# A change to a kernel

A Trainium2 kernel in raw Bass. Each change is traced through the code before it is run; then its result is given, and at the end why.

## The inputs

The reference program's inputs, by name, type and shape:

~~~text
x: float32 [8, 256, 256]
ctx_1024: float32 [8, 256, 256]
fside_Bx1xSxS2_0: float32 [8, 1, 256, 256]
L0_attn_in_proj_w: float32 [256, 1288]
L0_attn_conv_weight: float32 [768, 1, 4]
L0_attn_conv_bias: float32 [768]
L0_attn_dt_bias: float32 [8]
L0_attn_A_log: float32 [8]
L0_attn_D_param: float32 [8]
L0_attn_norm_weight: float32 [512]
L0_attn_out_proj_w: float32 [512, 256]
L0_xattn_Wq: float32 [1024, 256]
L0_xattn_Wk: float32 [1024, 256]
L0_xattn_Wv: float32 [1024, 256]
L0_xattn_Wo: float32 [256, 1024]
L0_ffn_g1: float32 [256]
L0_ffn_g2: float32 [256]
L0_ffn_wq: float32 [256, 256]
L0_ffn_wk: float32 [256, 64]
L0_ffn_wv: float32 [256, 64]
L0_ffn_wo: float32 [256, 256]
L0_ffn_gate: float32 [256, 4]
L0_ffn_w1: float32 [4, 256, 768]
L0_ffn_w2: float32 [4, 768, 256]
L0_ffn_w3: float32 [4, 256, 768]
~~~

## The kernel

This version passes the check below. Parts that the changes do not touch are left out, as marked.

~~~python
from contextlib import ExitStack
import numpy as np
import concourse.bass as bass
from concourse import mybir
F32 = mybir.dt.float32
I32 = mybir.dt.int32
FR = mybir.dt.float32r
ALU = mybir.AluOpType
ACT = mybir.ActivationFunctionType
AX_X = mybir.AxisListType.X
P = 128
B, S, D = 8, 256, 256
KD = D // P
TOK = B * S
GT = 4
NG = TOK // (P * GT)
GN = GT * P
QT = S // P
DI, NST, NH, HD, TAPS = 512, 128, 8, 64, 4
# ... lines 20 to 24 left out
XI = XH * XD
ET = XI // P
# ... lines 27 to 33 stand in the diff
HT = HID // P
NEG = -1e30
C_ID, C_UPTO, C_AFTER, C_CAUSAL, C_ROW, C_LOW = 0, 128, 256, 384, 640, 644
# ... lines 37 to 39 left out
NT = TOK // P
SLOTS = 2 * NT + NE - 1
SW = SLOTS + SLOTS % 2
def constants():
    c = np.zeros((P, C_ALL), np.float32)
    i = np.arange(P)
    c[:, C_ID:C_ID + P] = np.eye(P)
# ... lines 47 to 53 stand in the diff
    c[:, C_TOK:C_TOK + NT] = np.arange(NT)[None, :] * P + i[:, None]
    c[:, C_LEFT:C_LEFT + NT] = TOK - c[:, C_TOK:C_TOK + NT]
    return c
def rope_tables():
    inv = (1.0 / np.float32(10000.0) ** (np.arange(0, AD, 2, dtype=np.float32) / np.float32(AD))).astype(np.float32)
# ... lines 59 to 61 left out
def semaphores(nc, ctx, stage, names):
    return {n: ctx.enter_context(nc.semaphore(f"{stage}_{n}")) for n in names.split()}
# ... lines 64 to 66 left out
def split_matmul(pe, out, a, b, start, stop):
    (ah, al), (bh, bl) = a, b
    pe.matmul(out, ah, bl, start=start, stop=False)
    pe.matmul(out, al, bh, start=False, stop=False)
    return pe.matmul(out, ah, bh, start=False, stop=stop)
# ... lines 72 to 80 left out
    def link(self, ins):
        self.then(ins)
        self.sync()
# ... lines 84 to 90 left out
def root_seed(dve, ch, out, tmp):
    scaled, _, t = tmp
# ... lines 93 to 99 left out
    ch.link(dve.scalar_tensor_tensor(out=out, in0=q, scalar=-FIRST_TERM, in1=scaled, op0=ALU.add, op1=ALU.mult))
# ... lines 101 to 103 left out
    ch.link(dve.scalar_tensor_tensor(out=q, in0=q, scalar=1.0 / 0.375 ** 2, in1=t, op0=ALU.mult, op1=ALU.mult))
    ch.link(dve.scalar_tensor_tensor(out=p, in0=q, scalar=-10.0 / 3, in1=q, op0=ALU.add, op1=ALU.mult))
    ch.link(dve.scalar_tensor_tensor(out=out, in0=p, scalar=5.0, in1=out, op0=ALU.add, op1=ALU.mult))
# ... lines 107 to 126 left out
    for _ in range(n):
        pe.matmul(bank[:].rearrange("p (a b) -> p a b", b=P), K["identr"][:],
                  K["identr"][:].unsqueeze(1).to_broadcast([P, GN // P, P]), start=True, stop=True)
def part_high(act, out, psum, scale=None):
    if scale is None:
        return act.activation(out, psum, ACT.Copy)
    return act.activation(out, psum, ACT.Identity, scale=scale)
def part_low(dve, out, psum, high, scale=None):
    return dve.scalar_tensor_tensor(out=out, in0=psum, scalar=1.0 if scale is None else scale,
                                    in1=high.bitcast(F32), op0=ALU.mult, op1=ALU.subtract)
# ... lines 137 to 143 left out
def load_weights(nc, ctx, I, W, RAWS, K, XN, ps, stored):
# ... lines 145 to 147 left out
    for n in LATE:
        s[f"{n}_in"] = ctx.enter_context(nc.semaphore(f"w_{n}_in"))
    CONV, GATE = slice(DI, PROJ), slice(0, DI)
    with ExitStack() as own:
        st, mv, rstd, nt = (own.enter_context(nc.sbuf_tensor(f"w_{n}", shape, F32)) for n, shape in
# ... lines 153 to 158 left out
        def _(sp):
            sp.dma_start(XN[:], I["x"][0]).then_inc(s["x_in"], 16)
            sp.dma_start(raw[:, :, CONV], I["win"][:, :, CONV]).then_inc(s["win_conv_in"], 16)
# ... lines 162 to 168 stand in the diff
        def _(pe):
            pe.wait_ge(s["const_in"], 16)
            transposes_in(pe, xn, K["const"][:, C_ID:C_ID + P], ps, KD, s["x_normed"], s["x_turned"])
        @block.scalar
        def _(act):
            act.dma_start(K["const"][:], I["const"][:, 0:C_N]).then_inc(s["const_in"], 16)
            for n in ("rope", "taps", "tapb", "nw", "g1", "g2", "dtb", "alog", "dpar"):
                act.dma_start(K[n][:], I[n]).then_inc(s["small_in"], 16)
# ... lines 177 to 188 left out
        def _(dve):
# ... lines 190 to 206 left out
def project_values(pe, bank, n, context, W):
    t, half = n // 2, n % 2
    for k in range(KD):
        ins = split_matmul(pe, bank[:], [x[:, k, t * P:(t + 1) * P] for x in context],
                           [w[:, k, half * 512:(half + 1) * 512] for w in W["wv"]], k == 0, k == KD - 1)
# ... lines 212 to 220 left out
def project_dt(pe, bank, K, W):
    for k in range(KD):
        ins = split_matmul(pe, bank[0:NH, :], [w[:, k, PROJ - NH:PROJ] for w in W["win"]],
                           (K["uh"][:, k, :], K["ul"][:, k, :]), k == 0, k == KD - 1)
    return ins
def project_conv(pe, bank, n, K, W):
    w0 = DI + ORDER[n] * P
    for k in range(KD):
        ins = split_matmul(pe, bank[:], [w[:, k, w0:w0 + P] for w in W["win"]],
                           (K["uh"][:, k, :], K["ul"][:, k, :]), k == 0, k == KD - 1)
    return ins
def project_gate(pe, bank, t, K, W):
    for k in range(KD):
        ins = split_matmul(pe, bank[:], (K["uh"][:, k, t * P:(t + 1) * P], K["ul"][:, k, t * P:(t + 1) * P]),
                           [w[:, k, 0:DI] for w in W["win"]], k == 0, k == KD - 1)
    return ins
def stage_mamba(nc, ctx, g, I, W, RAWS, K, XN, XG, CX, ps, s, w, last):
    with ExitStack() as own:
        def sb(name, shape, dt=F32):
            return own.enter_context(nc.sbuf_tensor(f"a_{name}{g}", shape, dt))
# ... lines 241 to 262 left out
        ident = K["const"][:, C_ID:C_ID + P]
        upto, after = K["const"][:, C_UPTO:C_UPTO + P], K["const"][:, C_AFTER:C_AFTER + P]
        AHEAD = 2 if g else 0
# ... lines 266 to 462 left out
            def squares(t):
                act.wait_ge(s["y_gated"], t + 1)
                if t:
                    act.wait_ge(s["y_squares"], t)
                act.activation(sq, y[:, t % 2, :], ACT.Square, accum_out=ss[:, t:t + 1]).then_inc(s["y_squares"], 1)
# ... lines 468 to 609 left out
def stage_cross(nc, ctx, g, W, RAWS, K, XN, XG, CX, KL, ps, s, w, last):
    with ExitStack() as own:
        def sb(name, shape, dt=F32):
            return own.enter_context(nc.sbuf_tensor(f"b_{name}{g}", shape, dt))
# ... lines 614 to 624 left out
        AHEAD, PB = 3, 4
        pp = sb("pp", [P, PB, QT, S])
        nm, sums, rc = sb("nm", [P, PB, QT]), sb("sums", [P, PB, QT]), sb("rc", [P, PB, QT])
        pt = sb("pt", [P, 2, 2 * S])
        first_heads = sb("first_heads", [P, 2, ET // 2, GN], FR)
        PJ, S2, T2, O2 = (ps[0], ps[3]), ps[1:3], ps[4:6], ps[6:8]
        ident = K["const"][:, C_ID:C_ID + P]
        NU = ET * 2
        NHD = 2 * NU
        NV = GT * 2
        RB = [bank[:, i * D:(i + 1) * D] for bank in PJ for i in range(QT)]
# ... lines 636 to 682 left out
            def normalise(n):
                pool.wait_ge(s["sums_inverted"], n + 1)
                pool.tensor_tensor(pp[:, n % PB], pp[:, n % PB], rc[:, n % PB].unsqueeze(2).to_broadcast([P, QT, S]),
                                   ALU.mult).then_inc(s["probs_normalised"], 1)
# ... lines 687 to 711 left out
            def scores(n):
                u, hp = n // 2, n % 2
                j, b = u // 2, u % 2
                if b == 0 and hp == 0:
                    pe.wait_ge(MQ[j % 2], 32 * (j // 2 + 1))
                    pe.wait_ge(MK[j % 2], 64 * (j // 2 + 1))
                    pe.wait_ge(ML[j % 2], 64 * (j // 2 + 1))
                if n >= 2:
                    pe.wait_ge(s["scores_masked"], 2 * (n - 1))
                for qt in range(QT):
                    out = S2[n % 2][:, qt * S:(qt + 1) * S]
                    pe.matmul(out, qst[:, j % 2, hp, tokens(b, qt)], klst[j % 2][:, hp, b * S:(b + 1) * S],
                              start=True, stop=False)
                    ins = pe.matmul(out, qst[:, j % 2, hp, tokens(b, qt)], kst[:, j % 2, hp, b * S:(b + 1) * S],
                                    start=False, stop=True)
                ins.then_inc(s["scores_ready"], 1)
# ... lines 728 to 738 left out
            def values(u):
                j, b = u // 2, u % 2
                for hp in range(2):
                    pe.wait_ge(PT[hp], u + 1)
                if u >= 2:
                    pe.wait_ge(s["heads_low"], u - 1)
                for kt in range(QT):
                    for hp, rows in enumerate(own_rows):
                        ins = pe.matmul(O2[u % 2][rows, 0:S], va[:, b * QT + kt, 2 * j + hp, :],
                                        pt[:, hp, kt * S:(kt + 1) * S], start=kt == 0, stop=kt == QT - 1)
                ins.then_inc(s["values_ready"], 1)
# ... lines 750 to 799 left out
        def _(act):
# ... lines 801 to 806 left out
            def place(j, which):
                act.wait_ge(s["qk_projected"], projected(j, which))
                if which == 0:
                    if j >= 2:
                        act.wait_ge(s["scores_ready"], 4 * (j - 1))
                    for hp, r in enumerate(own_rows):
                        ins = act.activation(qst[r, j % 2, hp, :], bank_of(j, which)[r, :], ACT.Copy)
                    ins.then_inc(s["q_high"], 1)
                else:
                    if j:
                        act.wait_ge(MK[(j - 1) % 2], 64 * ((j - 1) // 2 + 1))
                        act.wait_ge(s["k_low"], j)
                    act.activation(kh[:], bank_of(j, which)[:], ACT.Copy).then_inc(s["k_high"], 1)
# ... lines 820 to 843 left out
            for n in range(2 * NU + 4):
                if n < NHD:
                    for qt in range(QT):
                        act.wait_ge(s["scores_masked"], 2 * n + qt + 1)
                        act.activation(pp[:, n % PB, qt, :], pp[:, n % PB, qt, :], ACT.Exp, bias=nm[:, n % PB, qt:qt + 1],
                                       scale=-1.0, accum_out=sums[:, n % PB, qt:qt + 1]).then_inc(s["probs_exp"], 1)
# ... lines 850 to 853 left out
                if n >= AHEAD and n - AHEAD < NHD and (n - AHEAD) % 2 == 0:
                    place_probs(n - AHEAD)
                if n >= 5 and n % 2 == 1:
                    high((n - 5) // 2)
# ... lines 858 to 864 stand in the diff
        def _(dve):
            ch = Chain(dve, s["chain"])
            def place_v(n):
                t, half, bank = n // 2, n % 2, ps[n % 4]
# ... lines 869 to 880 left out
            def invert(n):
                dve.wait_ge(s["probs_exp"], 2 * (n + 1))
                dve.reciprocal(rc[:, n % PB], sums[:, n % PB]).then_inc(s["sums_inverted"], 1)
            def place(n):
                dve.wait_ge(s["probs_turned"], n + 1)
                if n >= 2:
                    dve.wait_ge(s["values_ready"], n // 2)
                dve.tensor_copy(pt[:, 1, :], T2[1][:]).then_inc(s["probs_placed_by_vector"], 1)
# ... lines 889 to 930 left out
                dve.tensor_tensor(XG[:, t, :], XG[:, t, :], RB[t], ALU.add).then_inc(s["residual_added"], 1)
# ... lines 932 to 936 left out
def stage_attention(nc, ctx, g, I, W, K, XN, XG, RAW, rows_of, ps, s, weights_in, last):
    weights, at_rows, at_out = rows_of
    with ExitStack() as own:
# ... lines 940 to 949 stand in the diff
        nt, nt2, roots = sb("nt", [P, 3, GT]), sb("nt2", [P, 3, 2, GT]), sb("roots", [P, 2, GT])
        rstd, scale = roots[:, 0], roots[:, 1]
        mv = K["moments"]
        ln = sb("ln", [P, GT, D])
# ... lines 954 to 975 stand in the diff
        RB = (*SB, OB[0])
        NHD = 2 * AH
        PER = 2 * REP
        NEXT = (NHD - 10, NHD - 6)
        block = own.enter_context(nc.Block())
# ... lines 981 to 997 stand in the diff
        def _(sp):
            sp.dma_start(XN[:], I["x"][(g + 1) % NG]).then_inc(s["next_x_in"], 16)
            clear(sp, last)
# ... lines 1001 to 1007 left out
            sp.wait_ge(s["residual_added"], GT)
            sp.dma_start(at_out[g], XG[:]).then_inc(s["stored"], 16)
            sp.wait_ge(s["h_normed"], GT)
# ... lines 1011 to 1037 stand in the diff
            transposes_in(pe, xr, ident, TB, KD, s["y_normed"], s["y_turned"])
            keep_busy(pe, OB[1], K, 10)
            pe.wait_ge(s["y_low"], KD)
            for t in range(GT):
                for k in range(KD):
                    ins = split_matmul(pe, ps[t][:, 0:AQKV], (uh[:, k, t * P:(t + 1) * P], ul[:, k, t * P:(t + 1) * P]),
# ... lines 1044 to 1065 stand in the diff
                if i:
# ... lines 1067 to 1121 stand in the diff
                    for t in range(QT):
# ... lines 1123 to 1129 stand in the diff
            repeat_first(0)
            pe.wait_ge(s["v_copied"], 1)
            keep_busy(pe, BB, K, 6)
# ... lines 1133 to 1148 stand in the diff
                        pe.wait_ge(s["built_placed"], 3 * AKV - 3)
                        pe.wait_ge(s["next_normed"], GT)
                    else:
                        pe.wait_ge(s["next_low"], k)
# ... lines 1153 to 1179 stand in the diff
                project_conv(pe, RB[0], 1, K, W)
                project_gate(pe, RB[1], 0, K, W)
            else:
                keep_busy(pe, OB[1], K, 12)
            pe.wait_ge(s["h_normed"], GT)
            turn_half(1, xr, TB[0], s["h_turned"])
            if g < NG - 1:
                project_gate(pe, OB[0], 1, K, W).then_inc(s["next_projected"], 1)
                pe.wait_ge(s["next_projected"], 1)
        @block.scalar
        def _(act):
            for k in range(KD):
                act.wait_ge(s["y_turned"], k + 1)
# ... lines 1193 to 1272 stand in the diff
                act.wait_ge(s["h_turned"], hf + 1)
                for k in range(KD):
                    part_high(act, half(oh, hf)[:, k, :], turned(TB[1 - hf])[:, k, :], K["g2"][:, k:k + 1]).then_inc(s["h_high"], 1)
        @block.vector
        def _(dve):
# ... lines 1278 to 1296 left out
            for t in range(GT):
                dve.wait_ge(s["qkv_projected"], t + 1)
                src, a, b = halves(ps[t][:, 0:NR * AD]), halves(ra[:, t % 2]), halves(rb[:, t % 2])
                if t >= 2:
                    dve.wait_ge(s["qk_rotated"], t - 1)
                ch.then(dve.tensor_tensor(a, src, K["rope"][:, t % QT, 0, :].unsqueeze(1).unsqueeze(1)
                                          .to_broadcast([P, NR, 2, HALF]), ALU.mult))
# ... lines 1304 to 1337 stand in the diff
                        dve.wait_ge(s["next_x_in"], 16)
                    moments(dve, ch, XN[:, step, :], st[:, step, :], mvn[:, step, :])
                elif step == GT:
# ... lines 1341 to 1345 left out
                elif step == GT + 2:
                    root_last(dve, ch, rstn[:], tmp)
                else:
# ... lines 1349 to 1370 stand in the diff
                dve.tensor_tensor(ln[:, t, :], ln[:, t, :], RB[t][:, 0:D], ALU.add).then_inc(s["h_ready"], 1)
            def add_x(t):
                dve.wait_ge(s["h_ready"], t + 1)
                dve.tensor_tensor(XG[:, t, :], XG[:, t, :], ln[:, t, :], ALU.add).then_inc(s["residual_added"], 1)
            def norm(hf):
# ... lines 1376 to 1378 left out
                for t in range(hf * QT, (hf + 1) * QT):
                    dve.tensor_scalar(xr[:, t, :], ln[:, t, :], rs[:, t:t + 1], float(D) ** 0.5,
                                      ALU.mult, ALU.mult).then_inc(s["h_normed"], 1)
            def low(hf):
                dve.wait_ge(s["h_high"], (hf + 1) * KD)
                for k in range(KD):
                    part_low(dve, half(ol, hf)[:, k, :], turned(TB[1 - hf])[:, k, :], half(oh, hf)[:, k, :],
# ... lines 1386 to 1393 stand in the diff
            add(3)
            add_x(1)
# ... lines 1396 to 1401 left out
def stage_experts(nc, ctx, I, K, W, RAW, normed_rows, out, at_stage, ps, s, stored):
    with ExitStack() as own:
        def sb(name, shape, dt=F32):
            return own.enter_context(nc.sbuf_tensor("e_" + name, shape, dt))
# ... lines 1406 to 1433 left out
        ident = K["const"][:, C_ID:C_ID + P]
        upto, after = K["const"][:, C_UPTO:C_UPTO + P], K["const"][:, C_AFTER:C_AFTER + P]
        low_of = K["const"][:, C_LOW:C_LOW + NE * NE].rearrange("p (e j) -> p e j", e=NE)
        LG, SUMS, LIST = ps[7], ps[6], ps[5]
        UA, UB, UC, HT0, HT1, XB, DN = ps[0], ps[1], ps[2], ps[3], ps[4], ps[5], ps[6:8]
        END = HID - MID
        gathered = [s[f"gathered_{i}"] for i in range(3)]
        PIECES = [x for e in range(NE) for x in ((0, e, 0), (0, e, 1), (1, e, 0))]
# ... lines 1442 to 1728 left out
SEM_A = ("early_masked context_high context_low v_projected next_ctx next_mask x_times_dt decay_rates decay_sums decays_masked dt_projected dt_copied dt_turned "
         "conv_done conv_projected z_projected conv_silu x_turned small_bank_read chunk_scores "
         "decays_exp z_gated decay_sums_half scores_decayed y_product x_decayed state_part "
         "state_product y_gated y_low y_turned residual_added out_projected conv_begun minus_abs_dt "
         "exp_dt y_high y_squares chunk_decays_exp logits_ready logits_copied den_inverted rates_chain chain")
SEM_B = ("probs_placed_by_scalar probs_placed_by_vector q_moved_even q_moved_odd k_moved_even k_moved_odd "
         "k_low_moved_even k_low_moved_odd q_low k_high v_placed_by_scalar v_placed_by_vector v_projected k_low qk_projected "
# ... lines 1736 to 1745 stand in the diff
         "gathered_0 gathered_1 gathered_2 x_turned x_high x_low up_first up_last up_mid first_tanh last_tanh "
         "first_silu last_silu last_ready first_ready hidden_turned hidden_high hidden_low down_ready rows_scaled scattered")
def decoder_layer(nc, I, out):
    with ExitStack() as ctx:
        def sb(name, shape, dt=F32):
            return ctx.enter_context(nc.sbuf_tensor(name, shape, dt))
        ps = [ctx.enter_context(nc.psum_tensor(f"bank{i}", [P, 512], F32)) for i in range(8)]
        K = {"const": sb("const", [P, C_N]), "g2": sb("g2", [P, KD]), "logits": sb("logits", [P, NT, NE])}
# ... lines 1754 to 1760 left out
        with ExitStack() as attn:
            sA = semaphores(nc, attn, "a", SEM_A)
            sB = semaphores(nc, attn, "b", SEM_B)
            def sb(name, shape, dt=F32):
                return attn.enter_context(nc.sbuf_tensor(name, shape, dt))
            at_weights = nc.sbuf_base
            W = {"gate": gate}
            RAWS = {"gate": nc.alloc_sbuf_tensor_at("raw_gate", [P, KD, NE], F32, offset=at_gate_low)}
# ... lines 1769 to 1780 left out
            K["identr"] = sb("identr", [P, P], FR)
# ... lines 1782 to 1808 left out
    def rows(w):
        w = _np.asarray(w)
        return w.reshape(w.shape[0] // P, P, -1).transpose(1, 0, 2)
# ... lines 1812 to 1833 left out
    I = {n: nc.dram_tensor(f"in_{n}", a.shape, F32, kind="ExternalInput").ap()
                           for n, a in ((n, arrays[f"in_{n}"]) for n in laid)}
# ... lines 1836 to 1839 left out
~~~

## The check

Each version is built for the chip and then run in the instruction-level simulator with its race detector on. The run must end, and the outputs must be finite and agree with the reference within bounds. A version can fail by a data race, a semaphore race, a deadlock, NaN or inf, wrong values, a read of memory that it has not written, or a refusal by the build. The simulator fills memory that was never written with NaN and refuses most reads of bytes that still belong to an earlier tile.

## Change 1, to the kernel above

~~~diff
--- before.py
+++ after.py
@@ -27,7 +27,6 @@
 AH, AKV, AD = 16, 4, 16
 REP = AH // AKV
 AQKV = (AH + 2 * AKV) * AD
-AVW = AD + 1
 RMS_EPS = 1.1920928955078125e-07
 NE, HID = 4, 3 * D
 UP, MID = 2 * HID, 512
@@ -47,7 +46,7 @@
     c[:, C_UPTO:C_UPTO + P] = i[:, None] <= i[None, :]
     c[:, C_AFTER:C_AFTER + P] = i[:, None] > i[None, :]
     c[:, C_CAUSAL + P:C_CAUSAL + 2 * P] = np.where(i[None, :] > i[:, None], NEG, 0.0)
-    c[:, C_ROW:C_ROW + REP] = (i[:, None] % (REP * AD)) // AD == np.arange(REP)[None, :]
+    c[:, C_ROW:C_ROW + REP] = (i[:, None] % (REP * AD)) // (2 * AD) == np.arange(REP)[None, :]
     e = np.arange(NE)
     c[:, C_LOW:C_LOW + NE * NE] = (e[None, :] < e[:, None]).reshape(1, NE * NE)
     c[:, C_IOTA:C_IOTA + P] = i
@@ -162,7 +161,13 @@
             sp.dma_start(raw[:, :, GATE], I["win"][:, :, GATE]).then_inc(s["win_gate_in"], 16)
             sp.wait_ge(s["small_in"], 144)
             for n in LATE:
-                sp.dma_start(RAWS[n][:], I[n]).then_inc(s[f"{n}_in"], 16)
+                if n == "awo":
+                    for r in range(REP):
+                        for c in range(2):
+                            sp.dma_start(RAWS[n][(2 * r + c) * AD:(2 * r + c + 1) * AD],
+                                         I[n][(c * REP + r) * AD:(c * REP + r + 1) * AD]).then_inc(s["awo_in"], 16)
+                else:
+                    sp.dma_start(RAWS[n][:], I[n]).then_inc(s[f"{n}_in"], 16)
             sp.wait_ge(s["x_in"], 16)
             sp.sem_inc(stored, 32)
         @block.tensor
@@ -858,7 +863,7 @@
                 if n % 4 == 3 and n // 4 < len(SPLIT):
                     i = n // 4
                     name, k = SPLIT[i]
-                    act.wait_ge(w[f"{name}_in"], 16)
+                    act.wait_ge(w[f"{name}_in"], 32 * REP if name == "awo" else 16)
                     act.activation(piece_of(W[name][0], name, k, SIZE[name]), piece_of(RAWS[name], name, k, SIZE[name]),
                                    ACT.Copy).then_inc(w["cross_high"], 1)
         @block.vector
@@ -940,10 +945,9 @@
         def sb(name, shape, dt=F32):
             return own.enter_context(nc.sbuf_tensor(f"c_{name}{g}", shape, dt))
         if g < NG - 1:
-            qv = sb("qv", [P, 2, REP, GN], FR)
+            qv, kv = sb("qv", [P, 2, 2, GN], FR), sb("kv", [P, 2, 2, GN], FR)
         parts = sb("parts", [P, 2 * KD * GN], FR)
         xr = sb("xr", [P, GT, D])
-        qs = parts[:].rearrange("p (t g c d) -> p t g c d", t=GT, g=AKV, c=2)
         oh, ol = (x.rearrange("p (k n) -> p k n", k=KD) for x in (parts[:, 0:KD * GN], parts[:, KD * GN:2 * KD * GN]))
         K["h"] = oh, ol
         st, mvn, rstn = sb("st", [P, GT, 6]), sb("mvn", [P, GT, 2]), sb("rstn", [P, GT])
@@ -954,22 +958,22 @@
         sq, ss, rs = sb("sq", [P, D]), sb("ss", [P, GT]), sb("rs", [P, GT])
         uh, ul = K["uh"], K["ul"]
         NR, HALF = AH + AKV, AD // 2
-        ra, rb = sb("ra", [P, 2, NR * AD]), sb("rb", [P, 2, NR * AD])
         rot = sb("rot", [P, 2, NR * AD])
         ks = sb("ks", [P, GT, AKV, 2, AD], FR)
-        v = sb("v", [P, GT, AKV, AVW])
+        v = sb("v", [P, GT, AKV, 2 * AD])
         if g == NG - 1:
-            qv = sb("qv", [P, 2, REP, GN], FR)
-        kv = sb("kv", [P, 2, 2, GN], FR)
-        qb = rot[:].rearrange("p a b -> p (a b)")[:, 0:GN]
+            qv, kv = sb("qv", [P, 2, 2, GN], FR), sb("kv", [P, 2, 2, GN], FR)
+        heads = sb("heads", [P, KD, 2, GN], FR)
+        qs = heads[:].rearrange("p k b n -> p (k b n)"), parts[:]
         kT = sb("kT", [P, GN], FR)
-        repeat = sb("repeat", [P, 2 * AKV, 2 * REP, AD], FR)
-        NB = 3
-        pp = sb("pp", [P, 4, NB * P])
-        nm = sb("nm", [P, 4, QT])
-        pt = sb("pt", [P, 4, NB * P])
-        rc = sb("rc", [P, 2, 2 * QT])
-        ot = sb("ot", [P, GT, AH * AD])
+        repeat = sb("repeat", [P, 2 * AKV, 4, AD], FR)
+        repeated = repeat[:].rearrange("p (m a) b d -> p m (a b d)", a=2)
+        AHEAD, PB, VB_, NB = 3, 5, 2 * REP, 3
+        pp = sb("pp", [P, PB, NB * P])
+        nm, sums, rc = sb("nm", [P, PB, QT]), sb("sums", [P, PB, QT]), sb("rc", [P, PB, NB])
+        pt = sb("pt", [P, VB_, NB * P])
+        spare = pt[:].rearrange("p a b -> p (a b)")
+        ra, rb = (spare[:, i * 2 * NR * AD:(i + 1) * 2 * NR * AD].rearrange("p (a b) -> p a b", a=2) for i in range(2))
         ident, identr = K["const"][:, C_ID:C_ID + P], K["identr"][:]
         causal = K["const"][:, C_CAUSAL:C_CAUSAL + QT * P]
         BB, SB, TB, OB = ps[0], ps[1:4], ps[4:6], ps[6:8]
@@ -981,17 +985,30 @@
         FIRST = 2
         KB, QB, VB = TB, (OB[0], BB), (OB[1], OB[1])
         NORM = 8
-        early = pt[:, 3, 0:QT * P]
-        def first_q(hf):
-            return early if hf == 0 else qb[:, QT * P:GN]
         def cols(hf):
             return slice(hf * QT * P, (hf + 1) * QT * P)
-        def rows(r):
-            return K["const"][:, C_ROW + r:C_ROW + r + 1]
+        def rotated(x, t):
+            return rot[:, t % 2, x * AH * AD // 2:(x + 1) * AH * AD // 2].rearrange("p (a h d) -> p a h d", a=REP, h=2).unsqueeze(
+                2).to_broadcast([P, REP, 2, 2, AD])
+        def doubled(x, t):
+            at = t * 2 * REP * P
+            return qs[x][:, at // 2:at // 2 + REP * P].rearrange("p (a b h c d) -> p a b h c d", a=REP, b=2, h=2, c=2)
+        def pair(t, m, a):
+            at = (t * REP + m % 2 * 2 + a) * P
+            return qs[m // 2][:, at:at + P]
+        def rows(a):
+            return K["const"][:, C_ROW + a:C_ROW + a + 1]
         def half(t, hf):
             return t[:, :, hf * 2 * P:(hf + 1) * 2 * P]
         def turned(bank):
             return bank[:].rearrange("p (k n) -> p k n", k=KD)
+        def evacuated(i):
+            return (i + 1) // 2, slice((0, 0, S)[i], (GN, S, GN)[i])
+        def by_scalar(n):
+            return n % 3 == 0
+        def placed(n):
+            mine = [i for i in range(n + 1) if by_scalar(i) == by_scalar(n)]
+            return s["probs_placed_by_scalar" if by_scalar(n) else "probs_placed_by_vector"], len(mine)
         def where(n):
             return n // PER, n % PER // REP, n % REP
         @block.sync
@@ -1011,27 +1028,21 @@
             sp.dma_start(at_rows[g], xr[:]).then_inc(s["stored"], 16)
         @block.gpsimd
         def _(pool):
-            pool.memset(v[:, :, :, AD], 1.0).then_inc(s["ones_set"], 1)
+            pool.memset(v[:], 0.0).then_inc(s["values_cleared"], 1)
             pool.tensor_copy(repeat[:], identr.bitcast(F32).rearrange("p (a d) -> p a d", d=AD).unsqueeze(2)
-                             .to_broadcast([P, 2 * AKV, 2 * REP, AD])).then_inc(s["repeat_set"], 1)
+                             .to_broadcast([P, 2 * AKV, 4, AD])).then_inc(s["repeat_set"], 1)
             for t in range(GT):
-                pool.wait_ge(s["qk_high"], 2 * t + 2)
-                q = rot[:, t % 2, 0:AH * AD].rearrange("p (g d) -> p g d", g=AKV)
+                pool.wait_ge(s["qk_high"], 3 * t + 1)
                 k = rot[:, t % 2, AH * AD:NR * AD].rearrange("p (g d) -> p g d", g=AKV)
                 pool.tensor_tensor(ks[:, t, :, 1, :], k, ks[:, t, :, 0, :].bitcast(F32), ALU.subtract).then_inc(s["qk_low"], 1)
-                pool.tensor_tensor(qs[:, t, :, 1, :], q, qs[:, t, :, 0, :].bitcast(F32), ALU.subtract).then_inc(s["qk_low"], 1)
-            for hf in range(2):
-                pool.wait_ge(s["first_q_placed"], hf + 1)
-                for r in range(FIRST, REP):
-                    pool.tensor_scalar(qv[:, 0, r, cols(hf)], first_q(hf), rows(r), None,
-                                       ALU.mult).then_inc(s["q_masked"], 1)
-            for m in range(1, AKV):
-                pool.wait_ge(s["built_placed"], 3 * m - 2)
-                if m >= 2:
-                    pool.wait_ge(s["scores_ready"], PER * (m - 1))
-                for r in range(REP):
-                    pool.tensor_scalar(qv[:, m % 2, r, :], qb, rows(r), None,
-                                       ALU.mult).then_inc(s["q_masked"], 1)
+                for x in range(2):
+                    pool.wait_ge(s["qk_high"], 3 * t + 2 + x)
+                    pool.tensor_tensor(doubled(x, t)[:, :, :, :, 1, :], rotated(x, t), doubled(x, t)[:, :, :, :, 0, :].bitcast(F32),
+                                       ALU.subtract).then_inc(s["qk_low"], 1)
+            for n in range(NHD):
+                pool.wait_ge(s["sums_inverted"], n + 1)
+                pool.tensor_tensor(pp[:, n % PB].rearrange("p (i k) -> p i k", i=NB), pp[:, n % PB].rearrange("p (i k) -> p i k", i=NB),
+                                   rc[:, n % PB].unsqueeze(2).to_broadcast([P, NB, P]), ALU.mult).then_inc(s["probs_normalised"], 1)
         @block.tensor
         def _(pe):
             keep_busy(pe, OB[1], K, 16)
@@ -1044,22 +1055,20 @@
                                        [w[:, k, :] for w in W["aqkv"]], k == 0, k == KD - 1)
                 ins.then_inc(s["qkv_projected"], 1)
             def turn_first(hf):
-                pe.wait_ge(s["qk_low"], 2 * QT * (hf + 1))
+                pe.wait_ge(s["qk_low"], 3 * QT * (hf + 1))
                 for t in range(QT):
                     ins = pe.transpose(KB[hf][:, t * P:(t + 1) * P].bitcast(FR),
                                        ks[:, hf * QT + t].rearrange("p g c d -> p (g c d)"), identr)
                 ins.then_inc(s["k_turned"], 1)
-                for t in range(QT):
-                    ins = pe.transpose(QB[hf][:, t * P:(t + 1) * P].bitcast(FR),
-                                       qs[:, hf * QT + t, 0].rearrange("p a b -> p (a b)"), identr)
+                for a in range(2):
+                    for t in range(QT):
+                        ins = pe.transpose(QB[hf][:, (a * QT + t) * P:(a * QT + t + 1) * P].bitcast(FR), pair(hf * QT + t, 0, a), identr)
                 ins.then_inc(s["first_q_built"], 1)
             def repeat_first(hf):
                 pe.wait_ge(s["k_copied"], hf + 1)
                 if hf:
                     pe.wait_ge(s["first_kv_placed"], hf)
-                for part in range(2):
-                    ins = pe.matmul(VB[hf][:, part * QT * P:(part + 1) * QT * P],
-                                    repeat[:, part].rearrange("p a d -> p (a d)"), kT[:, cols(hf)], start=True, stop=True)
+                ins = pe.matmul(VB[hf][:, 0:QT * P], repeated[:, 0], kT[:, cols(hf)], start=True, stop=True)
                 ins.then_inc(s["first_kv_built"], 1)
             def build(i):
                 m, what = i // 3 + 1, i % 3
@@ -1067,55 +1076,46 @@
                     pe.wait_ge(s["built_placed"], i)
                 else:
                     pe.wait_ge(s["first_q_placed"], 2)
-                    pe.wait_ge(s["first_masked"], 2 * FIRST)
-                if what:
-                    pe.matmul(BB[:], repeat[:, 2 * m + what - 1].rearrange("p a d -> p (a d)"), kT[:], start=True,
-                              stop=True).then_inc(s["built_ready"], 1)
+                if what == 2:
+                    pe.matmul(BB[:], repeated[:, m], kT[:], start=True, stop=True).then_inc(s["built_ready"], 1)
                     return
                 for t in range(GT):
-                    ins = pe.transpose(BB[:, t * P:(t + 1) * P].bitcast(FR), qs[:, t, m].rearrange("p a b -> p (a b)"), identr)
+                    ins = pe.transpose(BB[:, t * P:(t + 1) * P].bitcast(FR), pair(t, m, what), identr)
                 ins.then_inc(s["built_ready"], 1)
             def scores(n):
                 m, b, r = where(n)
                 if m == 0:
-                    if r < FIRST:
-                        pe.wait_ge(s["first_masked"], FIRST * b + r + 1)
-                    else:
-                        pe.wait_ge(s["q_masked"], (REP - FIRST) * b + r + 1 - FIRST)
-                    if r == 0:
-                        pe.wait_ge(s["first_kv_placed"], b + 1)
-                else:
-                    if n % PER == 0:
-                        pe.wait_ge(s["built_placed"], 3 * m)
-                    if n % PER < REP:
-                        pe.wait_ge(s["q_masked"], REP * m + r + 1)
+                    pe.wait_ge(s["first_q_placed"], b + 1)
+                    pe.wait_ge(s["first_kv_placed"], b + 1)
+                elif n % PER == 0:
+                    pe.wait_ge(s["built_placed"], 3 * m)
                 if n < 3:
                     pe.wait_ge(s["v_copied"], n + 2)
                 else:
                     pe.wait_ge(s["scores_masked"], 2 * (n - 2))
                 for qt in range(QT):
                     at, w = (b * QT + qt) * P, (qt + 1) * P
-                    for part in range(2):
-                        ins = pe.matmul(SB[n % 3][:, qt * P:qt * P + w], qv[:, m % 2, r, at:at + P],
-                                        kv[:, m % 2, part, b * S:b * S + w], start=part == 0, stop=part == 1)
+                    ins = pe.matmul(SB[n % 3][:, qt * P:qt * P + w], qv[:, m % 2, r // 2, at:at + P],
+                                    kv[:, m % 2, r % 2, b * S:b * S + w], start=True, stop=True)
                 ins.then_inc(s["scores_ready"], 1)
             def turn(n):
-                pe.wait_ge(s["probs_exp"], 2 * (n + 1))
+                pe.wait_ge(s["probs_normalised"], n + 1)
                 if n >= 2:
-                    pe.wait_ge((s["probs_placed_by_scalar"], s["probs_placed_by_vector"])[n % 2], n // 2)
+                    pe.wait_ge(*placed(n - 2))
                 for i in range(NB):
-                    ins = pe.transpose(TB[n % 2][:, i * P:(i + 1) * P], pp[:, n % 4, i * P:(i + 1) * P], ident)
+                    ins = pe.transpose(TB[n % 2][:, i * P:(i + 1) * P], pp[:, n % PB, i * P:(i + 1) * P], ident)
                 ins.then_inc(s["probs_turned"], 1)
-            def values(n):
-                u, hp = n // 2, n % 2
-                b = where(n)[1]
-                pe.wait_ge((s["probs_placed_by_scalar"], s["probs_placed_by_vector"])[n % 2], n // 2 + 1)
-                if hp == 0 and u >= 2:
-                    pe.wait_ge(s["heads_normalised"], u - 1)
-                for qt, i, kt in ((0, 0, 0), (1, 1, 0), (1, 2, 1)):
-                    at = (hp * QT + qt) * AKV * AVW
-                    ins = pe.matmul(OB[u % 2][:, at:at + AKV * AVW], pt[:, n % 4, i * P:(i + 1) * P],
-                                    v[:, b * QT + kt].rearrange("p a b -> p (a b)"), start=kt == 0, stop=kt == qt)
+            def values(u):
+                m, b, _ = where(REP * u)
+                for r in range(REP):
+                    pe.wait_ge(*placed(REP * u + r))
+                out = [OB[m // 2][r * 2 * AD:(r + 1) * 2 * AD, b * S:(b + 1) * S] for r in range(REP)]
+                first, last = u % 4 == 0, u % 4 == 3
+                for r in range(REP):
+                    pe.matmul(out[r], v[:, b * QT, m, :], pt[:, (REP * u + r) % VB_, 0:2 * P], start=first, stop=False)
+                for r in range(REP):
+                    ins = pe.matmul(out[r][:, P:2 * P], v[:, b * QT + 1, m, :], pt[:, (REP * u + r) % VB_, 2 * P:NB * P],
+                                    start=False, stop=last)
                 ins.then_inc(s["values_ready"], 1)
             def turn_half(hf, src, bank, done):
                 for k in range(KD):
@@ -1123,7 +1123,6 @@
                         ins = pe.transpose(bank[:, (k * QT + t) * P:(k * QT + t + 1) * P],
                                            src[:, hf * QT + t, k * P:(k + 1) * P], ident)
                 ins.then_inc(done, 1)
-            pe.wait_ge(s["ones_set"], 1)
             pe.wait_ge(s["repeat_set"], 1)
             keep_busy(pe, OB[1], K, 8)
             turn_first(0)
@@ -1133,16 +1132,17 @@
             turn_first(1)
             scores(0)
             repeat_first(1)
-            scores(1)
+            for n in range(1, AHEAD):
+                scores(n)
             for n in range(NHD + 1):
-                if n + 2 < NHD:
-                    scores(n + 2)
+                if n + AHEAD < NHD:
+                    scores(n + AHEAD)
                 if n < NHD:
                     turn(n)
                 if n % PER in (0, 2, 4) and n // PER + 1 < AKV:
                     build(3 * (n // PER) + n % PER // 2)
-                if n >= 1:
-                    values(n - 1)
+                if n >= 4 and (n - 4) % REP == 0:
+                    values((n - 4) // REP)
                 if n in NEXT:
                     k = NEXT.index(n)
                     if k == 0:
@@ -1153,27 +1153,22 @@
                     for t in range(GT):
                         ins = pe.transpose(BB[:, t * P:(t + 1) * P], xr[:, t, k * P:(k + 1) * P], ident)
                     ins.then_inc(s["next_turned"], 1)
-                if n == NHD - 2:
-                    pe.wait_ge(s["heads_normalised"], (NHD - REP) // 2)
-                    turn_half(0, ot, BB, s["heads_turned"])
             def project(t):
-                pe.wait_ge(s["heads_low"], t // QT + 1)
+                pe.wait_ge(s["heads_low"], 2 + t // QT)
                 for k in range(KD):
-                    ins = split_matmul(pe, RB[t][:, 0:D], (oh[:, k, t * P:(t + 1) * P], ol[:, k, t * P:(t + 1) * P]),
+                    ins = split_matmul(pe, RB[t][:, 0:D], [heads[:, k, part, t * P:(t + 1) * P] for part in range(2)],
                                        [w[:, k, :] for w in W["awo"]], k == 0, k == KD - 1)
                 ins.then_inc(s["out_projected"], 1)
             pe.wait_ge(s["scores_masked"], 2 * NHD)
             project(0)
             project(1)
-            pe.wait_ge(s["heads_normalised"], NHD // 2)
-            turn_half(1, ot, TB[0], s["heads_turned"])
             if g < NG - 1:
                 pe.wait_ge(s["next_low"], KD)
-                project_dt(pe, OB[1], K, W)
+                project_conv(pe, BB, 0, K, W)
             project(2)
             project(3)
             if g < NG - 1:
-                project_conv(pe, BB, 0, K, W)
+                project_dt(pe, OB[1], K, W)
             pe.wait_ge(s["h_normed"], QT)
             turn_half(0, xr, TB[1], s["h_turned"])
             if g < NG - 1:
@@ -1193,80 +1188,77 @@
                 part_high(act, uh[:, k, :], TB[k][:], K["g1"][:, k:k + 1]).then_inc(s["y_high"], 1)
             def split(t):
                 act.wait_ge(s["qk_rotated"], t + 1)
-                q = rot[:, t % 2, 0:AH * AD].rearrange("p (g d) -> p g d", g=AKV)
                 k = rot[:, t % 2, AH * AD:NR * AD].rearrange("p (g d) -> p g d", g=AKV)
                 act.activation(ks[:, t, :, 0, :], k, ACT.Copy).then_inc(s["qk_high"], 1)
-                act.activation(qs[:, t, :, 0, :], q, ACT.Copy).then_inc(s["qk_high"], 1)
+                for x in range(2):
+                    act.activation(doubled(x, t)[:, :, :, :, 0, :], rotated(x, t), ACT.Copy).then_inc(s["qk_high"], 1)
             def copy_k(hf):
                 act.wait_ge(s["k_turned"], hf + 1)
                 act.activation(kT[:, cols(hf)], KB[hf][:, 0:QT * P], ACT.Copy).then_inc(s["k_copied"], 1)
-            def mask_first(hf, r):
-                act.wait_ge(s["first_q_built"], hf + 1)
-                act.activation(qv[:, 0, r, cols(hf)], QB[hf][:, 0:QT * P], ACT.Copy, scale=rows(r)).then_inc(s["first_masked"], 1)
             def place_first_q(hf):
                 act.wait_ge(s["first_q_built"], hf + 1)
-                act.activation(first_q(hf), QB[hf][:, 0:QT * P], ACT.Copy).then_inc(s["first_q_placed"], 1)
+                act.activation(qv[:, 0, :, cols(hf)], QB[hf][:].rearrange("p (a n) -> p a n", a=2), ACT.Copy).then_inc(s["first_q_placed"], 1)
             def place_first_kv(hf):
                 act.wait_ge(s["first_kv_built"], hf + 1)
-                act.activation(kv[:, 0, :, cols(hf)], VB[hf][:].rearrange("p (c n) -> p c n", c=2),
-                               ACT.Copy).then_inc(s["first_kv_placed"], 1)
+                for a in range(2):
+                    ins = act.activation(kv[:, 0, a, cols(hf)], VB[hf][:, 0:QT * P], ACT.Copy, scale=rows(a))
+                ins.then_inc(s["first_kv_placed"], 1)
             def built(i):
                 m, what = i // 3 + 1, i % 3
                 act.wait_ge(s["built_ready"], i + 1)
-                if what == 0:
-                    act.wait_ge(s["q_masked"], 2 * (REP - FIRST) + REP * (m - 1))
-                    ins = act.activation(qb, BB[:], ACT.Copy)
+                if m >= 2:
+                    act.wait_ge(s["scores_ready"], PER * (m - 1))
+                if what == 2:
+                    for a in range(2):
+                        ins = act.activation(kv[:, m % 2, a, :], BB[:], ACT.Copy, scale=rows(a))
                 else:
-                    if m >= 2:
-                        act.wait_ge(s["scores_ready"], PER * (m - 1))
-                    ins = act.activation(kv[:, m % 2, what - 1, :], BB[:], ACT.Copy)
+                    ins = act.activation(qv[:, m % 2, what, :], BB[:], ACT.Copy)
                 ins.then_inc(s["built_placed"], 1)
+            def place(n):
+                act.wait_ge(s["probs_turned"], n + 1)
+                if n >= VB_:
+                    act.wait_ge(s["values_ready"], n // REP - 1)
+                act.activation(pt[:, n % VB_, :], TB[n % 2][:, 0:NB * P], ACT.Copy).then_inc(s["probs_placed_by_scalar"], 1)
+            def heads_high(i):
+                act.wait_ge(s["values_ready"], (4, 8, 8)[i])
+                j, at = evacuated(i)
+                part_high(act, heads[:, j, 0, at], OB[j][:, at]).then_inc(s["heads_high"], 1)
             split(0)
             split(1)
             split(2)
             copy_k(0)
-            mask_first(0, 0)
+            place_first_q(0)
             place_first_kv(0)
             split(3)
-            place_first_q(0)
-            mask_first(0, 1)
             copy_k(1)
             place_first_q(1)
             place_first_kv(1)
-            mask_first(1, 0)
-            mask_first(1, 1)
-            for n in range(NHD + 1):
+            for n in range(NHD + AHEAD + 1):
                 if n < NHD:
                     act.wait_ge(s["scores_masked"], 2 * n + 1)
-                    act.activation(pp[:, n % 4, 0:P], pp[:, n % 4, 0:P], ACT.Exp, bias=nm[:, n % 4, 0:1],
-                                   scale=-1.0).then_inc(s["probs_exp"], 1)
+                    act.activation(pp[:, n % PB, 0:P], pp[:, n % PB, 0:P], ACT.Exp, bias=nm[:, n % PB, 0:1],
+                                   scale=-1.0, accum_out=sums[:, n % PB, 0:1]).then_inc(s["probs_exp"], 1)
                     act.wait_ge(s["scores_masked"], 2 * n + 2)
-                    act.activation(pp[:, n % 4, P:NB * P], pp[:, n % 4, P:NB * P], ACT.Exp, bias=nm[:, n % 4, 1:2],
-                                   scale=-1.0).then_inc(s["probs_exp"], 1)
-                if n >= 1 and n % 2:
-                    place = n - 1
-                    act.wait_ge(s["probs_turned"], place + 1)
-                    if place >= 4:
-                        act.wait_ge(s["values_ready"], place - 3)
-                    act.activation(pt[:, place % 4, :], TB[place % 2][:, 0:NB * P], ACT.Copy).then_inc(s["probs_placed_by_scalar"], 1)
-                if n % PER in (1, 3, 5) and n // PER + 1 < AKV:
-                    built(3 * (n // PER) + n % PER // 2)
-                if n - 2 in NEXT:
-                    k = NEXT.index(n - 2)
+                    act.activation(pp[:, n % PB, P:NB * P], pp[:, n % PB, P:NB * P], ACT.Exp, bias=nm[:, n % PB, 1:2],
+                                   scale=-1.0, accum_out=sums[:, n % PB, 1:2]).then_inc(s["probs_exp"], 1)
+                if n >= AHEAD and n - AHEAD < NHD and by_scalar(n - AHEAD):
+                    place(n - AHEAD)
+                if n >= AHEAD and (n - AHEAD) % PER in (0, 2, 4) and (n - AHEAD) // PER + 1 < AKV:
+                    built(3 * ((n - AHEAD) // PER) + (n - AHEAD) % PER // 2)
+                if n - AHEAD - 1 in NEXT:
+                    k = NEXT.index(n - AHEAD - 1)
                     act.wait_ge(s["next_turned"], k + 1)
                     part_high(act, uh[:, k, :], BB[:]).then_inc(s["next_high"], 1)
-                if n == NHD - 1:
-                    act.wait_ge(s["heads_turned"], 1)
-                    part_high(act, half(oh, 0), turned(BB)).then_inc(s["heads_high"], 1)
+                if n - AHEAD - 1 == 4 * REP:
+                    heads_high(0)
+            heads_high(1)
+            heads_high(2)
             def squares(t):
                 act.wait_ge(s["h_ready"], t + 1)
                 if t:
                     act.wait_ge(s["h_squares"], t)
                 act.activation(sq[:], ln[:, t, :], ACT.Square, accum_out=ss[:, t:t + 1]).then_inc(s["h_squares"], 1)
-            squares(0)
-            act.wait_ge(s["heads_turned"], 2)
-            part_high(act, half(oh, 1), turned(TB[0])).then_inc(s["heads_high"], 1)
-            for t in range(1, GT):
+            for t in range(GT):
                 squares(t)
             act.wait_ge(s["out_projected"], GT)
             for hf in range(2):
@@ -1304,34 +1296,34 @@
                 ch.then(dve.tensor_tensor(b[:, :, 0], src[:, :, 1], table(t, 1), ALU.mult))
                 ch.link(dve.tensor_tensor(b[:, :, 1], src[:, :, 0], table(t, 2), ALU.mult))
                 if t >= 2:
-                    dve.wait_ge(s["qk_low"], 2 * (t - 1))
+                    dve.wait_ge(s["qk_low"], 3 * (t - 1))
                 dve.tensor_tensor(rot[:, t % 2, :], ra[:, t % 2, :], rb[:, t % 2, :], ALU.add).then_inc(s["qk_rotated"], 1)
-                dve.tensor_copy(v[:, t, :, 0:AD],
-                                ps[t][:, NR * AD:AQKV].rearrange("p (h d) -> p h d", d=AD)).then_inc(s["v_copied"], 1)
+                if t == 0:
+                    dve.wait_ge(s["values_cleared"], 1)
+                dve.tensor_copy(v[:, t].rearrange("p (a e) d -> p a (e d)", e=2).rearrange("p a (f d) -> p a f d", d=AD)[:, :, 0:4:3, :],
+                                ps[t][:, NR * AD:AQKV].rearrange("p (a e d) -> p a e d", e=2, d=AD)).then_inc(s["v_copied"], 1)
             def masked(n):
                 dve.wait_ge(s["scores_ready"], n + 1)
-                if n >= 4:
-                    dve.wait_ge(s["probs_turned"], n - 3)
+                if n >= PB:
+                    dve.wait_ge(s["probs_turned"], n - PB + 1)
                 for qt in range(QT):
                     w = slice(qt * P, qt * P + (qt + 1) * P)
-                    dve.tensor_tensor_reduce(out=pp[:, n % 4, w], in0=SB[n % 3][:, w], in1=causal[:, (QT - 1 - qt) * P:QT * P],
+                    dve.tensor_tensor_reduce(out=pp[:, n % PB, w], in0=SB[n % 3][:, w], in1=causal[:, (QT - 1 - qt) * P:QT * P],
                                              scale=-AD ** -0.5, scalar=3e38, op0=ALU.add, op1=ALU.min,
-                                             accum_out=nm[:, n % 4, qt:qt + 1]).then_inc(s["scores_masked"], 1)
+                                             accum_out=nm[:, n % PB, qt:qt + 1]).then_inc(s["scores_masked"], 1)
+            def invert(n):
+                dve.wait_ge(s["probs_exp"], 2 * (n + 1))
+                dve.reciprocal(rc[:, n % PB, 0:QT], sums[:, n % PB])
+                dve.reciprocal(rc[:, n % PB, QT:NB], sums[:, n % PB, QT - 1:QT]).then_inc(s["sums_inverted"], 1)
             def place(n):
                 dve.wait_ge(s["probs_turned"], n + 1)
-                if n >= 4:
-                    dve.wait_ge(s["values_ready"], n - 3)
-                dve.tensor_copy(pt[:, n % 4, :], TB[n % 2][:, 0:NB * P]).then_inc(s["probs_placed_by_vector"], 1)
-            def normalise(u):
-                m, b, r = where(2 * u)
-                h = m * REP + r
-                dve.wait_ge(s["values_ready"], 2 * u + 2)
-                src = OB[u % 2][:, 0:2 * QT * AKV * AVW].rearrange("p (h q d) -> p h q d", h=2, q=QT)
-                o = rc[:, u % 2].rearrange("p (h q) -> p h q", h=2)
-                ch.link(dve.reciprocal(o, src[:, :, :, m * AVW + AD]))
-                dve.tensor_tensor(ot[:, b * QT:(b + 1) * QT, h * AD:(h + 2) * AD].rearrange("p q (h d) -> p h q d", h=2),
-                                  src[:, :, :, m * AVW:m * AVW + AD],
-                                  o.unsqueeze(3).to_broadcast([P, 2, QT, AD]), ALU.mult).then_inc(s["heads_normalised"], 1)
+                if n >= VB_:
+                    dve.wait_ge(s["values_ready"], n // REP - 1)
+                dve.tensor_copy(pt[:, n % VB_, :], TB[n % 2][:, 0:NB * P]).then_inc(s["probs_placed_by_vector"], 1)
+            def heads_low(i):
+                dve.wait_ge(s["heads_high"], i + 1)
+                j, at = evacuated(i)
+                part_low(dve, heads[:, j, 1, at], OB[j][:, at], heads[:, j, 0, at]).then_inc(s["heads_low"], 1)
             def next_norm(step):
                 if step < GT:
                     if step == 0:
@@ -1349,22 +1341,23 @@
                     for t in range((step - GT - 3) * 2, (step - GT - 2) * 2):
                         dve.tensor_scalar(xr[:, t, :], XN[:, t, :], mvn[:, t, 0:1], rstn[:, t:t + 1],
                                           ALU.subtract, ALU.mult).then_inc(s["next_normed"], 1)
-            for n in range(NHD + 3):
+            for n in range(NHD + AHEAD + 1):
                 if n < NHD:
                     masked(n)
+                if 1 <= n <= NHD:
+                    invert(n - 1)
                 if NORM <= n < NORM + GT + 5:
                     next_norm(n - NORM)
-                if n - 3 in NEXT:
-                    k = NEXT.index(n - 3)
+                if n - AHEAD - 2 in NEXT:
+                    k = NEXT.index(n - AHEAD - 2)
                     dve.wait_ge(s["next_high"], k + 1)
                     part_low(dve, ul[:, k, :], BB[:], uh[:, k, :]).then_inc(s["next_low"], 1)
-                if 1 <= n <= NHD and (n - 1) % 2:
-                    place(n - 1)
-                if n >= 3 and n % 2:
-                    normalise((n - 3) // 2)
-                if n == NHD:
-                    dve.wait_ge(s["heads_high"], 1)
-                    part_low(dve, half(ol, 0), turned(BB), half(oh, 0)).then_inc(s["heads_low"], 1)
+                if n >= AHEAD and n - AHEAD < NHD and not by_scalar(n - AHEAD):
+                    place(n - AHEAD)
+                if n - AHEAD - 2 == 4 * REP:
+                    heads_low(0)
+            heads_low(1)
+            heads_low(2)
             def add(t):
                 dve.wait_ge(s["out_projected"], t + 1)
                 dve.wait_ge(s["layer_norm_ready"], t + 1)
@@ -1386,8 +1379,6 @@
                              K["g2"][:, k:k + 1]).then_inc(s["h_low"], 1)
             add(0)
             add(1)
-            dve.wait_ge(s["heads_high"], 2)
-            part_low(dve, half(ol, 1), turned(TB[0]), half(oh, 1)).then_inc(s["heads_low"], 1)
             norm(0)
             add(2)
             add_x(0)
@@ -1736,10 +1727,10 @@
          "scores_masked scores_ready probs_exp sums_inverted probs_normalised probs_turned values_ready heads_low "
          "x_turned x_low out_projected q_high heads_high "
          "x_high chain residual_added")
-SEM_C = ("next_projected first_q_built first_q_placed first_kv_built first_kv_placed first_masked v_copied next_x_in residual_added stored h_low ones_set repeat_set qk_high qk_low built_placed scores_ready "
-         "q_masked y_normed y_turned y_low qkv_projected built_ready scores_masked "
-         "probs_exp probs_placed_by_scalar probs_placed_by_vector probs_turned heads_normalised values_ready "
-         "k_turned k_copied next_normed next_low next_turned heads_turned heads_low out_projected h_normed "
+SEM_C = ("next_projected first_q_built first_q_placed first_kv_built first_kv_placed v_copied next_x_in residual_added stored h_low values_cleared repeat_set qk_high qk_low built_placed scores_ready "
+         "sums_inverted probs_normalised y_normed y_turned y_low qkv_projected built_ready scores_masked "
+         "probs_exp probs_placed_by_scalar probs_placed_by_vector probs_turned values_ready "
+         "k_turned k_copied next_normed next_low next_turned heads_low out_projected h_normed "
          "h_turned y_high qk_rotated next_high heads_high h_ready h_squares h_high chain layer_norm_ready")
 SEM_E = ("tables_in logits_ready logits_copied logits_shifted gate_exp chain chosen counted weights_rounded "
          "positions_ready lists_ready slots_ready weights_high weights_low_by_pool weights_low_by_vector "
~~~

### Trace

1. The hunks, in the diff's order.
   - `AVW` is dropped. The `C_ROW` columns become a mask over 32-partition groups.
   - `awo` arrives by eight DMAs on `awo_in`, and the scalar wait becomes `32 * REP`.
   - Buffers: `qv` shrinks, `kv` moves up, `heads` is new. `ra`/`rb` lie in `pt`, `pp` has 5 slots, `pt` has 8, `sums` is new, and `ot` is gone.
   - Helpers: `rotated`, `doubled`, `pair`, `evacuated`, `placed`.
   - Pool clears `v`, makes the low q parts and normalises `pp`.
   - PE: q pairs in `QB`/`BB`, one k build per m, one matmul per score block, `values(u)` into `OB` by quadrant, and `project` from `heads`.
   - Scalar and vector: new placement split, `invert`, `heads_high`/`heads_low`.
   - `SEM_C` names change.

2. `awo` rows. Head m*4+r lands in `OB[m // 2]` at row 32r + 16(m%2). The load puts source row (4c+r)*16 at (2r+c)*16 = 32r+16c, with c = m%2, so they agree. Eight DMAs give 8*16 = 128 = `32 * REP`. Only the full total is awaited, so partial counts cannot pass for completion. The code that makes the low part is left out.

3. Space in bytes per partition: `ra`/`rb` -5120, `qv` -8192, `heads` +8192, `repeat` -2048, `pp` +1536, `pt` +6144, `ot` -4096, `v` +960, small ones +76. The net is -2548. Is `xr`, stored by DMA perhaps past the stage, moved? For g < 3 it was behind 16384+8192; now `qv` and `kv` are 8192 each, so the offset is the same.

4. q layout. `doubled(x, t)` covers 512 columns from t*512, as a*128+b*64+h*32+c*16+d. `rotated` gives heads 8x+2a+h, with b a zero step. `pair(t, m, a)` takes block m%2*2+a, hence heads 4m+2a+h. After the transpose, partition = 64b+32h+16c+d.
   k: `ks` puts g*32+c*16+d on the partitions, and `repeated[:, m]` selects high k four times, then low k four times, so partition = 64(part)+16(copy)+d. `rows(a)` keeps p%64//32 == a.
   For r, `qv[.., r // 2]` and `kv[.., r % 2]` leave the head with h = r%2. The sum is (k high + k low)(q high + q low), the full product, so one matmul with `start=True, stop=True` suffices.

5. Operand dimensions. `doubled(...)[:, :, :, :, 0, :]` has four free dims [4,2,2,16] with steps 128,64,32,1. The first three merge into one of 16 by 32. `rotated` has steps 32,0,16,1, and the last two merge, leaving three. The Trainium skill describes a 4-D layout for an operand, and names 3-D patterns for one Vector layout. After merging, all fit; whether the builder merges is not printed. This remains a small risk of refusal.

6. `v`. The target [P,2,4,16] with `0:4:3` picks f = 0 and 3, so even m fills the first 16 of its 32 and odd m the last 16. The source is [P,2,2,16], of 64 columns 320:384. Zeros come from Pool's `memset`, and vector waits `values_cleared` at t = 0 before any write. PE has passed `v_copied` 4 in `scores(2)`.

7. `ra`/`rb` use elements 0 to 1279 of `pt`, slots 0 to 3. The first placement follows `scores(0)`, which PE issues after `turn_first(1)` with `qk_low` >= 12, hence after all four rotations. `rot[:, t % 2]` is rewritten after `qk_low` 3(t-1): for t = 2 that is 3, Pool's three operations of t = 0, which themselves awaited scalar's three. Closed.

8. First phase. Scalar runs split 0, 1, 2, `copy_k(0)`, `place_first_q(0)`, `place_first_kv(0)`, split 3. `turn_first(0)` needs `qk_low` 6, from splits 0 and 1. `repeat_first(0)` needs `k_copied` 1. `turn_first(1)` needs 12, after split 3. `scores(0)` needs `first_q_placed` 1, `first_kv_placed` 1 and `v_copied` 2. `repeat_first(1)` needs `k_copied` 2 and the earlier read of `OB[1]`. All are reached in order. `SB[0..2]` are ps[1..3], freed at `v_copied` 2, 3, 4 as n+2 says.

9. Main loop.
   - `turn(n)` needs exp(n), `invert(n)` at vector trip n+1, and `placed(n-2)` at trip n+1 of either engine. Trip n+1 needs `scores(n+1)`, issued already.
   - PE n = 4 issues `scores(7)`, `turn(4)`, `build(2)`, then `values(0)`, which waits on placement 3: scalar trip 6, count 2. It needs masked(6), available.
   - PE n = 5: `scores(8)` waits `built_placed` 3, given at scalar trip 7, needing masked(7) with `probs_turned` >= 3. Reached.
   - n = 21: `scores(24)` waits 9. `build(8)` came at n = 20 and is placed at scalar trip 23, which needs only scores(23), issued at n = 20.
   - n = 32: `values(7)` waits on 30 (scalar trip 33) and 31 (vector trip 34), both inside `range(36)`. No cycle.

10. Slot reuse. `masked(5)` writes `pp` slot 0 after `probs_turned` 1. That turn implies normalisation 0, so `sums`, `rc` and `nm` slot 0 are free. `pt` slot 4 at n = 12 waits `values_ready` 2, which is `values(1)`, the reader of 4 to 7. `qv`/`kv` slot 0 for m = 2 waits `scores_ready` 8, and slot 1 for m = 3 waits 16. `invert` has two reciprocals and one increment; ScalarE/VectorE queues are strict FIFO by the Trainium skill's PSUM page, and the outputs are disjoint.

11. PSUM bits. u = 0 has `start=True` in four separate quadrants and clears the bank's bits there. u = 1 writes columns 256:512 with the bit clear and so overwrites. u = 2 adds m = 1 on top, where zero padding keeps rows 0:16. The second loop adds key tile 1 to query tile 1. u = 4 restarts in `OB[1]`. The skill's "PSUM — Partial Sum Buffer" page gives just this rule. `OB[0]` was freed by `first_q_placed`, `OB[1]` by `first_kv_placed` 2.

12. `heads` aliases `qs[0]` (m = 0, 1), last read by builds up to n = 2. `heads_high(0)` waits `values_ready` 4, at n = 16, later on PE. `parts` (m = 2, 3) is last read at n = 18; `oh` comes after the loop. `project(0)` needs `heads_low` 2: bank 0 whole and columns 0:256 of bank 1. `project(2)` and `project(3)` need 3, which also frees `OB[0]` for `RB[3]`.

13. `heads_high(2)` reads `OB[1]` columns 256:512 while `heads_low(1)` may read 0:256: same bank, same quadrants, nothing between them. The skill says such a read pair collides on silicon. No byte is written, so it is no ordinary data race; whether the check's simulator reports read against read is not shown. This is the main open danger.

14. Tail. `project_conv(BB)` waits `next_low` 2, vector's last read of `BB`. `project_dt(OB[1])` follows `heads_low` 3. Every new semaphore used stands in `SEM_C`, and no printed line uses a removed one. `NEXT` = (22, 26): k = 1 at PE 26 waits `next_low` 1 from vector trip 27, whose scores exist since n = 24.

15. Addresses, counts and arithmetic all close. The riskiest new access is the shared read of `OB[1]` in step 13, then the four-dim operands of step 5. The accumulated `OB` banks close by `first = u % 4 == 0`. The forecast is a pass, with a bank conflict as the likeliest alternative.

Verdict before the run: it passes the check (chance of passing: 72 in 100).

### Result

The version failed with a data race.

~~~text
PsumBankConflict: PSUM bank conflict (core 0): DVE READ(bank7) and the earlier Activation READ(bank7) both use PSUM bank 7, partitions 0-31, and nothing orders them: the earlier instruction is Activation instruction #325 and engine DVE is only synchronized with Activation instructions through #324.
Prior Instruction I-3587 : ACT Activation wait:S[c_values_ready]>=8 out=[dt.float32r@c_heads0_set+1280:[[2048, 128], [1, 256]]] in=[dt.float32@bank7_set+256:[[512, 128], [1, 256]], 0, 1, 0] func=ActivationFunctionType.Copy  update:S[c_heads_high]++1
Current Instruction I-3999 : DVE TensorScalarPtr wait:S[c_heads_high]>=2 out=[dt.float32r@c_heads0_set+1536:[[2048, 128], [1, 256]]] in=[dt.float32@bank7_set:[[512, 128], [1, 256]], 1, dt.float32@c_heads0_set+1024:[[2048, 128], [1, 256]]] op0=AluOpType.mult reverse0=False op1=AluOpType.subtract reverse1=False apply_transpose=False is_tensor_scalar_addr=False is_scalar_tensor_tensor=True is_tensor_tensor_scan=False negate_second_output=False  update:S[c_heads_low]++1
~~~

## Trying a fix

Step 13 found it. Activation #325, `heads_high(2)`, reads bank7 from column 256; I-3999, `heads_low(1)`, reads bank7 from column 0. Its wait `c_heads_high>=2` reaches only #324, `heads_high(1)`. The repair orders the pair on ScalarE, leaving `project(0)` its early release.

~~~diff
--- before.py
+++ after.py
@@ -1222,4 +1222,6 @@
             def heads_high(i):
                 act.wait_ge(s["values_ready"], (4, 8, 8)[i])
+                if i == 2:
+                    act.wait_ge(s["heads_low"], 2)
                 j, at = evacuated(i)
                 part_high(act, heads[:, j, 0, at], OB[j][:, at]).then_inc(s["heads_high"], 1)
~~~

The second read of `OB[1]` by ScalarE now starts after `heads_low(1)` has completed, and `heads_low(2)` still waits for `heads_high` 3, so the bank's readers alternate. No cycle arises: `heads_low(1)` needs only `heads_high` 2, and the third `heads_low` increment follows the new wait. No space or count changes. A fault in the tail or a later group, hidden so far, remains the main risk. Chance of passing: 83 in 100.

The patched version passed the check.

The pass confirms that ordering the two reads was enough, with no hidden fault stopping the run; it was not run on a chip. The patch cures the fault and orders only this pair. It gives up the overlap of `heads_low(1)` with `heads_high(2)`. A wait for `heads_high` 3 in `heads_low(1)` would order the pair too, but would release `project(0)` only after `heads_high(2)`.

## Why change 1 failed

Two engines on one PSUM bank and quadrant must be ordered, even when both only read and their columns are disjoint; the Trainium skill's PSUM page gives this rule. Before the change the halves lay in `BB` and `TB[0]`, and each was read whole by ScalarE before VectorE's wait let it in.

A chip would be harmed when the reads overlap: that page measured ScalarE-read with VectorE-read raising `PSUM_COLLISION`, mostly with wrong data.

The trace in hindsight. Step 13 found the exact pair and then discounted it: "No byte is written, so it is no ordinary data race; whether the check's simulator reports read against read is not shown". The result reports this PSUM bank conflict as a data race, and the cited page counts reads against reads as a collision. The absence of a write was no reason to expect a pass.

The counts settle the pair before any run: no wait in the failing version orders the third `heads_high` increment against `heads_low(1)`. Step 13 states this rightly with "nothing between them", and its "may" is right for the overlap in time; only the discount was wrong.

Step 15 then says "Addresses, counts and arithmetic all close" with this one open, and ranks it below a pass.

The space sum of -2548 bytes, the loop trips in step 9 and the q and k layout recount correctly. The refusal doubted in step 5 did not occur: the build went through, and the patched version passed with those operands unchanged.

To carry over. When two engines use one PSUM bank, as when ScalarE and VectorE evacuate it in pieces, check that each access of one engine is ordered against every access of the other in the same bank and 32-partition quadrant. Disjoint columns and read-only access do not excuse a pair; different quadrants or different banks do.
